# Layer-2 and layer-3 edge phases and the closing node phase: ScalarE issue order, and the residual add divided between VectorE and GpSimd

A Trainium2 kernel in raw Bass, reviewed for correctness before it was run.

## The reference

~~~python
import numpy as np
import jax
import jax.numpy as jnp
def _softmax(x, axis=-1):
    return jax.nn.softmax(x, axis=axis)
def _gelu(x):
    return jax.nn.gelu(x, approximate=True)
def _silu(x):
    return jax.nn.silu(x)
def _sigmoid(x):
    return jax.nn.sigmoid(x)
def _layernorm(x, axis=-1, eps=1e-05):
    m = jnp.mean(x, axis=axis, keepdims=True)
    v = jnp.var(x, axis=axis, keepdims=True)
    return (x - m) / jnp.sqrt(v + eps)
def _scatter_add(tgt, idx, src, axis=0):
    return tgt.at[idx].add(src)
def _segment_sum(src, seg, n):
    return jax.ops.segment_sum(src, seg, n)
kernel_name = 'mk_gnn_resnorm_d4_gnn_r32_349134'
def setup_inputs(seed: int=0):
    np.random.seed(seed)
    _w = jnp.asarray
    def _rec_inputs():
        import jax
        import jax.numpy as jnp
        _gk = jax.random.key(seed)
        x = -0.0006008 + 1.001 * jax.random.normal(jax.random.fold_in(_gk, 1), (50000, 256), jnp.float32)
        src = jax.random.randint(jax.random.fold_in(_gk, 2), (25000,), 0, 50000, jnp.int32)
        dst = jax.random.randint(jax.random.fold_in(_gk, 3), (25000,), 0, 50000, jnp.int32)
        _o = jnp.argsort(dst, stable=True)
        src = src[_o]
        dst = dst[_o]
        edge_attr_256 = 2.93046e-05 + 1.00006 * jax.random.normal(jax.random.fold_in(_gk, 13), (25000, 256), jnp.float32)
        edge_attr_64 = 0.000189758 + 1.00013 * jax.random.normal(jax.random.fold_in(_gk, 14), (25000, 64), jnp.float32)
        return (x, src, dst, edge_attr_256, edge_attr_64)
    x, src, dst, edge_attr_256, edge_attr_64 = _rec_inputs()
    def _L0_gnn_setup():
        import jax, jax.numpy as jnp
        import numpy as np
        N, E, D = (10000, 10000, 256)
        BN_EPS = 1e-05
        key = jax.random.key(seed)
        ks = jax.random.split(key, 9)
        x = jax.random.normal(ks[0], (N, D), dtype=jnp.float32)
        edge_index = jax.random.randint(ks[1], (2, E), 0, N, dtype=jnp.int64)
        edge_embed = jax.random.normal(ks[2], (E, D), dtype=jnp.float32)
        s = 1.0 / np.sqrt(D)
        W1 = jax.random.uniform(ks[3], (D, D), jnp.float32, -s, s)
        b1 = jax.random.uniform(ks[4], (D,), jnp.float32, -s, s)
        gamma = jnp.ones((D,), jnp.float32)
        beta = jnp.zeros((D,), jnp.float32)
        W2 = jax.random.uniform(ks[5], (D, D), jnp.float32, -s, s)
        b2 = jax.random.uniform(ks[6], (D,), jnp.float32, -s, s)
        eps = jnp.zeros((1,), jnp.float32)
        return {'x': x, 'edge_index': edge_index, 'edge_embed': edge_embed, 'W1': W1, 'b1': b1, 'gamma': gamma, 'beta': beta, 'W2': W2, 'b2': b2, 'eps': eps}
    _L0_gnn_all = _L0_gnn_setup()
    _L0_gnn_in = {k: v for k, v in _L0_gnn_all.items() if k in ('W1', 'b1', 'gamma', 'beta', 'W2', 'b2', 'eps')}
    del _L0_gnn_all
    def _L1_gnn_setup():
        import jax, jax.numpy as jnp
        import numpy as np
        N_NODES = 50000
        N_EDGES = 25000
        NODE_IN = 256
        EDGE_OUT = 64
        GLOBAL_IN = 128
        NODE_OUT = 256
        HIDDEN = 512
        N_GRAPHS = 64
        key = jax.random.key(seed)
        ks = jax.random.split(key, 8)
        x = jax.random.normal(ks[0], (N_NODES, NODE_IN), dtype=jnp.float32)
        edge_index = jax.random.randint(ks[1], (2, N_EDGES), 0, N_NODES, dtype=jnp.int64)
        edge_attr = jax.random.normal(ks[2], (N_EDGES, EDGE_OUT), dtype=jnp.float32)
        u = jax.random.normal(ks[3], (N_GRAPHS, GLOBAL_IN), dtype=jnp.float32)
        batch = jnp.sort(jax.random.randint(ks[4], (N_NODES,), 0, N_GRAPHS, dtype=jnp.int64))
        in_dim = NODE_IN + EDGE_OUT + GLOBAL_IN
        b1s = 1.0 / np.sqrt(in_dim)
        b2s = 1.0 / np.sqrt(HIDDEN)
        W1 = jax.random.uniform(ks[5], (in_dim, HIDDEN), dtype=jnp.float32, minval=-b1s, maxval=b1s)
        b1 = jnp.zeros((HIDDEN,), dtype=jnp.float32)
        W2 = jax.random.uniform(ks[6], (HIDDEN, NODE_OUT), dtype=jnp.float32, minval=-b2s, maxval=b2s)
        b2 = jnp.zeros((NODE_OUT,), dtype=jnp.float32)
        return {'x': x, 'edge_index': edge_index, 'edge_attr': edge_attr, 'u': u, 'batch': batch, 'W1': W1, 'b1': b1, 'W2': W2, 'b2': b2}
    _L1_gnn_all = _L1_gnn_setup()
    _L1_gnn_in = {k: v for k, v in _L1_gnn_all.items() if k in ('u', 'W1', 'b1', 'W2', 'b2')}
    del _L1_gnn_all
    def _L2_gnn_setup():
        import jax, jax.numpy as jnp
        import numpy as np
        N, E, IN_DIM, H, D = (50000, 25000, 256, 8, 32)
        ALPHA = 0.2
        key = jax.random.key(seed)
        ks = jax.random.split(key, 6)
        feat = jax.random.normal(ks[0], (N, IN_DIM), dtype=jnp.float32)
        src = jax.random.randint(ks[1], (E,), 0, N, dtype=jnp.int32)
        dst = jax.random.randint(ks[2], (E,), 0, N, dtype=jnp.int32)
        W = jax.random.normal(ks[3], (IN_DIM, H * D), dtype=jnp.float32) * 0.05
        attn_l = jax.random.normal(ks[4], (H, D), dtype=jnp.float32)
        attn_r = jax.random.normal(ks[5], (H, D), dtype=jnp.float32)
        return {'feat': feat, 'src': src, 'dst': dst, 'W': W, 'attn_l': attn_l, 'attn_r': attn_r}
    _L2_gnn_all = _L2_gnn_setup()
    _L2_gnn_in = {k: v for k, v in _L2_gnn_all.items() if k in ('W', 'attn_l', 'attn_r')}
    del _L2_gnn_all
    def _L3_gnn_setup():
        import jax, jax.numpy as jnp
        import numpy as np
        N_NODES = 50000
        N_EDGES = 25000
        F_IN = 256
        HEADS = 4
        C_OUT = 64
        NEG_SLOPE = 0.2
        key = jax.random.key(seed)
        k0, k1, k2, k3, k4, k5 = jax.random.split(key, 6)
        x = jax.random.normal(k0, (N_NODES, F_IN), dtype=jnp.float32)
        edge_index = jax.random.randint(k1, (2, N_EDGES), 0, N_NODES, dtype=jnp.int64)
        s = 1.0 / np.sqrt(F_IN)
        W = jax.random.uniform(k2, (HEADS * C_OUT, F_IN), minval=-s, maxval=s, dtype=jnp.float32)
        att_src = jax.random.normal(k3, (HEADS, C_OUT), dtype=jnp.float32) * 0.1
        att_dst = jax.random.normal(k4, (HEADS, C_OUT), dtype=jnp.float32) * 0.1
        bias = jnp.zeros((HEADS * C_OUT,), dtype=jnp.float32)
        return {'x': x, 'edge_index': edge_index, 'W': W, 'att_src': att_src, 'att_dst': att_dst, 'bias': bias}
    _L3_gnn_all = _L3_gnn_setup()
    _L3_gnn_in = {k: v for k, v in _L3_gnn_all.items() if k in ('W', 'att_src', 'att_dst', 'bias')}
    del _L3_gnn_all
    return {'x': x, 'src': src, 'dst': dst, 'edge_attr_256': edge_attr_256, 'edge_attr_64': edge_attr_64, 'L0_gnn_W1': _L0_gnn_in['W1'], 'L0_gnn_b1': _L0_gnn_in['b1'], 'L0_gnn_gamma': _L0_gnn_in['gamma'], 'L0_gnn_beta': _L0_gnn_in['beta'], 'L0_gnn_W2': _L0_gnn_in['W2'], 'L0_gnn_b2': _L0_gnn_in['b2'], 'L0_gnn_eps': _L0_gnn_in['eps'], 'L1_gnn_u': _L1_gnn_in['u'], 'L1_gnn_W1': _L1_gnn_in['W1'], 'L1_gnn_b1': _L1_gnn_in['b1'], 'L1_gnn_W2': _L1_gnn_in['W2'], 'L1_gnn_b2': _L1_gnn_in['b2'], 'L2_gnn_W': _L2_gnn_in['W'], 'L2_gnn_attn_l': _L2_gnn_in['attn_l'], 'L2_gnn_attn_r': _L2_gnn_in['attn_r'], 'L3_gnn_W': _L3_gnn_in['W'], 'L3_gnn_att_src': _L3_gnn_in['att_src'], 'L3_gnn_att_dst': _L3_gnn_in['att_dst'], 'L3_gnn_bias': _L3_gnn_in['bias']}
def reference(x, src, dst, edge_attr_256, edge_attr_64, L0_gnn_W1, L0_gnn_b1, L0_gnn_gamma, L0_gnn_beta, L0_gnn_W2, L0_gnn_b2, L0_gnn_eps, L1_gnn_u, L1_gnn_W1, L1_gnn_b1, L1_gnn_W2, L1_gnn_b2, L2_gnn_W, L2_gnn_attn_l, L2_gnn_attn_r, L3_gnn_W, L3_gnn_att_src, L3_gnn_att_dst, L3_gnn_bias):
    import jax
    import jax.numpy as jnp
    def _L0_gnn_ref(x, edge_index, edge_embed, W1, b1, gamma, beta, W2, b2, eps):
        import jax, jax.numpy as jnp
        import numpy as np
        N, E, D = (10000, 10000, 256)
        BN_EPS = 1e-05
        row, col = (edge_index[0], edge_index[1])
        msg = x[col] * edge_embed
        agg = jax.ops.segment_sum(msg, row, num_segments=x.shape[0])
        h = (1.0 + eps) * x + agg
        h1 = h @ W1 + b1
        mean = jnp.mean(h1, axis=0)
        var = jnp.mean(jnp.square(h1 - mean), axis=0)
        h1 = (h1 - mean) * jax.lax.rsqrt(var + BN_EPS) * gamma + beta
        h1 = jax.nn.relu(h1)
        return h1 @ W2 + b2
    def _L1_gnn_ref(x, edge_index, edge_attr, u, batch, W1, b1, W2, b2):
        import jax, jax.numpy as jnp
        import numpy as np
        N_NODES = 50000
        N_EDGES = 25000
        NODE_IN = 256
        EDGE_OUT = 64
        GLOBAL_IN = 128
        NODE_OUT = 256
        HIDDEN = 512
        N_GRAPHS = 64
        n = x.shape[0]
        src = edge_index[0]
        sums = jax.ops.segment_sum(edge_attr, src, num_segments=n)
        counts = jax.ops.segment_sum(jnp.ones((edge_attr.shape[0],), edge_attr.dtype), src, num_segments=n)
        edge_attr_agg = sums / jnp.maximum(counts, 1.0)[:, None]
        u_expanded = u[batch]
        combined = jnp.concatenate([x, edge_attr_agg, u_expanded], axis=1)
        h = jax.nn.relu(combined @ W1 + b1)
        return h @ W2 + b2
    def _L2_gnn_ref(feat, src, dst, W, attn_l, attn_r):
        import jax, jax.numpy as jnp
        import numpy as np
        N, E, IN_DIM, H, D = (50000, 25000, 256, 8, 32)
        ALPHA = 0.2
        n = feat.shape[0]
        ft = (feat @ W).reshape(n, H, D)
        a1 = jnp.einsum('nhd,hd->nh', ft, attn_l)
        a2 = jnp.einsum('nhd,hd->nh', ft, attn_r)
        e = jax.nn.leaky_relu(a1[src] + a2[dst], negative_slope=ALPHA)
        m = jax.ops.segment_max(e, dst, num_segments=n)
        ex = jnp.exp(e - m[dst])
        s = jax.ops.segment_sum(ex, dst, num_segments=n)
        alpha = ex / s[dst]
        msg = ft[src] * alpha[:, :, None]
        out = jax.ops.segment_sum(msg, dst, num_segments=n)
        return jax.nn.elu(out.reshape(n, H * D))
    def _L3_gnn_ref(x, edge_index, W, att_src, att_dst, bias):
        import jax, jax.numpy as jnp
        import numpy as np
        N_NODES = 50000
        N_EDGES = 25000
        F_IN = 256
        HEADS = 4
        C_OUT = 64
        NEG_SLOPE = 0.2
        N = x.shape[0]
        H, C = att_src.shape
        loops = jnp.arange(N, dtype=edge_index.dtype)
        src = jnp.concatenate([edge_index[0], loops])
        dst = jnp.concatenate([edge_index[1], loops])
        h = (x @ W.T).reshape(N, H, C)
        a_s = jnp.einsum('nhc,hc->nh', h, att_src)
        a_d = jnp.einsum('nhc,hc->nh', h, att_dst)
        e = jax.nn.leaky_relu(a_s[src] + a_d[dst], NEG_SLOPE)
        m = jax.ops.segment_max(e, dst, num_segments=N)
        m = jnp.where(jnp.isfinite(m), m, 0.0)
        p = jnp.exp(e - m[dst])
        denom = jax.ops.segment_sum(p, dst, num_segments=N)
        alpha = p / (denom[dst] + 1e-16)
        msg = alpha[:, :, None] * h[src]
        out = jax.ops.segment_sum(msg, dst, num_segments=N)
        out = out.reshape(N, H * C) + bias
        out = jax.nn.elu(out) + x
        return out
    edge_index = jnp.stack([src, dst])
    batch0 = jnp.zeros((50000,), jnp.int32)
    x = _layernorm(x + _L0_gnn_ref(x, edge_index, edge_attr_256, L0_gnn_W1, L0_gnn_b1, L0_gnn_gamma, L0_gnn_beta, L0_gnn_W2, L0_gnn_b2, L0_gnn_eps), axis=-1)
    x = _layernorm(x + _L1_gnn_ref(x, edge_index, edge_attr_64, L1_gnn_u, batch0, L1_gnn_W1, L1_gnn_b1, L1_gnn_W2, L1_gnn_b2), axis=-1)
    x = _layernorm(x + _L2_gnn_ref(x, src, dst, L2_gnn_W, L2_gnn_attn_l, L2_gnn_attn_r), axis=-1)
    x = _layernorm(x + _L3_gnn_ref(x, edge_index, L3_gnn_W, L3_gnn_att_src, L3_gnn_att_dst, L3_gnn_bias), axis=-1)
    return x
_drawn_inputs = setup_inputs
def setup_inputs(seed=0):
    import zlib
    import numpy as np
    out = dict(_drawn_inputs(seed))
    spreads = {'L0_gnn_gamma': (1.0, 0.2),
     'L0_gnn_beta': (0.0, 0.1),
     'L1_gnn_b1': (0.0, 0.1),
     'L1_gnn_b2': (0.0, 0.1),
     'L3_gnn_bias': (0.0, 0.1)}
    factors = {'L0_gnn_b1': 8.0, 'L2_gnn_attn_r': 2.764, 'L3_gnn_att_src': 3.07, 'L3_gnn_att_dst': 7.865}
    for name, (base, spread) in spreads.items():
        noise = np.random.default_rng([zlib.crc32(name.encode()), seed]).standard_normal(out[name].shape)
        drawn = base * np.exp(spread * noise) if base else spread * noise
        out[name] = jnp.asarray(drawn.astype(out[name].dtype))
    for name, factor in factors.items():
        out[name] = (out[name] * factor).astype(out[name].dtype)
    return out
~~~

## The kernel before

This version passed the check below.

Parts that the change does not touch are left out, as marked.

~~~python
import numpy as np
import concourse.bass as bass
from concourse import mybir
from contextlib import ExitStack
class Step:
    def __init__(self, s, b, n):
        self.s, self.b, self.n = s, b, n
    def plus(self, d):
        t = self.b + d
        return Step(self.s + d, t % 2, self.n + t // 2)
    def known(self):
        return isinstance(self.s, int)
def run_steps(eng, total, body, start=0, peel=2, tail=2):
    first, last = (start + peel + 1) // 2, (start + total - tail) // 2
    for s in range(start, 2 * first):
        body(Step(s, s % 2, s // 2))
    with eng.Fori(first, last) as n:
        body(Step(2 * n, 0, n))
        body(Step(2 * n + 1, 1, n))
    for s in range(2 * last, start + total):
        body(Step(s, s % 2, s // 2))
def at(s):
# ... lines 23 to 58 left out
def gnn_program(nc, x, src, dst, ea256, ea64,
# ... lines 60 to 63 left out
    ALU = mybir.AluOpType
    ACT = mybir.ActivationFunctionType
    AXX = mybir.AxisListType.X
    P = 128
    N, D = x.shape
    E, DE = ea64.shape
    HID = w1_1.shape[1]
    H2, H3 = al_2.shape[0], as_3.shape[0]
    FH = D // P
    KH = HID // P
    J = 4
    STEP = P * J
    BIG = 1.0e30
    LN_EPS = 1e-5
    SLOPE = 0.2
    NS = -(-N // STEP)
    NLAST = (N - (NS - 1) * STEP) // J
    ES = -(-E // STEP)
    ELAST = (E - (ES - 1) * STEP) // J
    assert (NS - 1) * STEP + NLAST * J == N and (ES - 1) * STEP + ELAST * J == E
    C = J * (-(-E // (P * J)))
    EFULL = E // C
    EREM = E - EFULL * C
    CS = C // J
    assert EFULL == P - 1 and EREM > 1
    TROWS = 3 * P * (-(-(N + J * P + 1) // (3 * P)))
    TW0 = D + DE + 4
    AW = 16
    TW = D + AW
    SC, MC = D, D + AW // 2
    tab0 = nc.dram_tensor("tab0", [TROWS, TW0], F32).ap()
    tab = nc.dram_tensor("tab", [N, TW], F32).ap()
    EP = P * C
    xd_d = nc.dram_tensor("xd_d", [EP, D], F32).ap()
    raw_d = nc.dram_tensor("raw_d", [EP, TW], F32).ap()
    xl_d = nc.dram_tensor("xl_d", [EP, D], F32).ap()
    fe_d = nc.dram_tensor("fe_d", [P * NS * J, 1], I32).ap()
    h1_d = nc.dram_tensor("h1_d", [NS, P, FH, STEP], F32).ap()
    x2_d = nc.dram_tensor("x2_d", [N, D], F32).ap()
    x3_d = nc.dram_tensor("x3_d", [N, D], F32).ap()
    WC = D + 2 * H3
# ... lines 105 to 113 left out
    with ctx:
        def sb(name, shape, dt=F32):
            return ctx.enter_context(nc.sbuf_tensor(name, shape, dt))
        def sem(name):
            return ctx.enter_context(nc.semaphore(name))
# ... lines 119 to 142 left out
        expo = sb("expo", [P, 2 * J])
        lneps = sb("lneps", [P, 2 * J])
        bnA = sb("bnA", [P, FH])
        bnB = sb("bnB", [P, FH])
        IDX = sb("IDX", [P, 4, C], I32)
# ... lines 148 to 154 left out
        NEG = sb("NEG", [P, CS, H2, J + 1])
        KEEP = sb("KEEP", [P, CS, H2, J + 1])
        FIRST = sb("FIRST", [P, C], I32)
        EID = sb("EID", [P, C], I32)
        FE = sb("FE", [P, NS * J], I32)
        CT = {L: sb(f"CT{L}", [P, P]) for L in (2, 3)}
# ... lines 161 to 164 left out
        ARENA = 32 * 1024
# ... lines 166 to 187 left out
        psum = ctx.enter_context(nc.psum_tensor("psum", [P, 8, 512], F32))
# ... lines 189 to 194 left out
        PHASES = []
# ... lines 196 to 204 left out
        NX, NC, NR, NGR, GRP = 3, 3, 19, 6, 6
        UNROLLED = NX * NC * ES
# ... lines 207 to 210 left out
        TRI = [j * (j + 1) // 2 * P for j in range(J + 1)]
# ... lines 212 to 227 left out
        NSLOT = NR + len(borrowed)
# ... lines 229 to 251 left out
        PADROW = N + J * P
        NFILL = TROWS // (3 * P)
        FILL = 12
# ... lines 255 to 338 left out
        def p1_gpsimd(pool):
# ... lines 340 to 361 left out
            pool.memset(expo[:, :], -0.5).then_inc(s_c["id"], 1)
            pool.memset(lneps[:, :], LN_EPS).then_inc(s_c["id"], 1)
            pool.wait_ge(q["idx"], 64)
            def gather(i):
# ... lines 366 to 523 left out
        HEAD = NS - 6
        NHEAD, NREST = HEAD * STEP, N - HEAD * STEP
        tA = take([FH, 1])
        p2_end = cursor[0]
        MEAN = 2 * FH + 6
        p2 = {k: sem(f"p2_{k}") for k in ("h", "tr", "hT", "mm", "h1", "st", "fin", "sq")}
        NB = 4
# ... lines 531 to 533 left out
        USES = [(NS + NB - 1 - b) // NB for b in range(NB)]
# ... lines 535 to 556 left out
        def p2_vector(v):
# ... lines 558 to 597 left out
            v.wait_ge(r["fin"], MEAN)
            v.tensor_scalar(tA, mvb[:, :, 1:2], LN_EPS, None, ALU.add).then_inc(r["fin"], 1)
            v.wait_ge(r["sq"], 1)
            v.tensor_tensor(out=bnA[:, :], in0=tA[:, :, 0], in1=colv[:, 1, :], op=ALU.mult).then_inc(r["fin"], 1)
# ... lines 602 to 666 left out
        class Norm:
            def __init__(self, sems):
                self.st = take([J, 6])
                self.mv = take([J, 2])
                self.ve = take([J])
                self.rs = take([J])
                self.hold = take([1])
                self.s = sems
            def stats(self, v, k, r):
                for j in range(J):
                    v.bn_stats(self.st[:, j, :], r[:, j, :]).then_inc(self.s["st"], 1)
                wait(v, self.s["ve"], k.s)
                v.wait_ge(self.s["st"], J * (k.s + 1))
                v.memset(self.hold, 0.0)
                for j in range(J):
                    v.bn_aggr(self.mv[:, j, :], self.st[:, j, :]).then_inc(self.s["mv"], 1)
            def rstd(self, pool, k):
                pool.wait_ge(self.s["mv"], J * (k.s + 1))
                pool.tensor_tensor(out=self.ve, in0=self.mv[:, :, 1], in1=lneps[:, 0:J], op=ALU.add).then_inc(self.s["ve"], 1)
                wait(pool, self.s["y"], J * k.s)
                pool.wait_ge(self.s["ve"], k.s + 1)
                pool.tensor_tensor(out=self.rs, in0=self.ve, in1=expo[:, 0:J], op=ALU.pow).then_inc(self.s["rs"], 1)
            def scale(self, v, k, r, y):
                v.wait_ge(self.s["rs"], k.s + 1)
# ... lines 691 to 707 left out
        lonec = take([2, J])
        lnA = Norm({k: sem(f"lnA_{k}") for k in ("st", "mv", "ve", "rs", "y")})
        lnB = Norm({k: sem(f"lnB_{k}") for k in ("st", "mv", "ve", "rs", "y")})
        p3 = {k: sem(f"p3_{k}") for k in ("y", "xb", "mmA", "rA", "mx", "rc", "em", "tr", "T", "hidw", "hidr",
                                          "x1b", "mmB", "rB")}
# ... lines 713 to 719 left out
        LATE = 8
# ... lines 721 to 726 left out
        BA, BT, BR, BB = 0, 2, 3, 6
        HB = (BR, BR + 1, BR + 2, BA + 1)
# ... lines 729 to 874 left out
        def p3_vector(v):
# ... lines 876 to 894 left out
            def second(k):
# ... lines 896 to 906 left out
                for j in range(J):
# ... lines 908 to 913 left out
                    elif j == 2:
                        v.wait_ge(lonely["lvar"], 3 * k.s + 2)
                        v.tensor_scalar(lonev[:, k.b, :], lone[:, 1, :], 0.25, 0.25 * LN_EPS, ALU.mult, ALU.add).then_inc(lonely["lvar"], 1)
                    v.tensor_scalar(x2[:, k.b, j, :], x1b[:, k.b, j, :], lnB.mv[:, j, 0:1], lnB.rs[:, j:j + 1],
                                    ALU.subtract, ALU.mult).then_inc(lnB.s["y"], 1)
# ... lines 919 to 992 left out
        NG = 4
        AHEAD = 3
        F0, NF = 2, 6
        NEGATE, QUARTER = -1.0, 0.25
# ... lines 997 to 1055 left out
        e2 = {k: Signal(sem(f"e2_{k}")) for k in
              ("tab", "rowd", "zero", "head", "hrow", "ev", "chain", "eL", "M", "d", "w", "s", "tail", "cf", "B", "A", "S", "xc",
               "mn", "ex", "u", "r", "nm", "end", "spread", "top", "wx", "wT", "old", "z", "wf", "new", "fix", "fixed")}
        e2.update(tr=Signal(p2["tr"], NS), mm=Signal(p2["mm"], FH * NS), st=Signal(lnA.s["st"], J * NS), mv=Signal(lnA.s["mv"], J * NS),
                  ve=Signal(lnA.s["ve"], NS), rs=Signal(lnA.s["rs"], NS), y=Signal(lnA.s["y"], J * NS))
        e2_gs = [Signal(e1_xg[b], 16 * J * sum(min(GRP, ES - GRP * h) for h in range(b, -(-ES // GRP), NGR))) for b in range(NG)]
        e2_gd = [Signal(n_x[b], 16 * USES[b]) for b in range(NG)]
# ... lines 1063 to 1065 left out
        CHAIN = 6
# ... lines 1067 to 1095 left out
        def e2_gpsimd(pool):
# ... lines 1097 to 1104 left out
            def scatter(s, j):
                c = J * s + j
                wait(pool, e2["y"], c + 1)
                pool.indirect_dma_start(out=x3_d[:, :], out_offset=bass.IndirectOffsetOnAxis(ap=IDX[:, 2, c:c + 1], axis=0),
                                        in_=y2[:, s % NG, j, :], in_offset=None, bounds_check=N - 1, oob_is_err=False).then_inc(e2_sc[s % NG].sem, 16)
            def rstd(n, ve, neg, rs, nm, busy):
                wait(pool, e2["ve"], 2 * n + 2)
                wait(pool, e2["y"], busy)
                pool.tensor_tensor(out=rs, in0=ve, in1=expo[:, 0:ve.shape[1]], op=ALU.pow).then_inc(e2["rs"].sem, 1)
                wait(pool, e2["rs"], n + 1)
                pool.tensor_tensor(out=nm, in0=neg, in1=rs, op=ALU.mult).then_inc(e2["nm"].sem, 1)
# ... lines 1116 to 1181 left out
            for h in range(H2):
                done = pe.transpose(psum[:, F0 + h // 4, (h % 4) * P:(h % 4 + 1) * P], zb2[:, h, :], ident[:, :])
            done.then_inc(e2["spread"].sem, 1)
            wait(pe, e2["wT"], 1)
            for h in range(H2):
                pe.matmul(psum[:, F0 + 2, h * (D // H2):(h + 1) * (D // H2)], wT2[:, h, :], endrow2[:, h * (D // H2):(h + 1) * (D // H2)], start=True, stop=True)
            for h in range(H2):
                done = pe.matmul(psum[:, F0 + 3, h:h + 1], wT2[:, h, :], endrow2[:, SC2 + h:SC2 + h + 1], start=True, stop=True)
            done.then_inc(e2["spread"].sem, 1)
        def e2_scalar(act):
            def ev(s, j):
                wait(act, e2["tr"], J * s + j + 1)
                wait(act, e2["mm"], J * s + j - 1)
                act.activation(xT2[:, j % 2, :, :], psum[:, j % 2, :].rearrange("p (i n) -> p i n", n=P), ACT.Copy).then_inc(e2["ev"].sem, 1)
            def ex(s):
                wait(act, e2["d"], 2 * (s + 1))
                wait(act, e2["cf"], 3 * (s - 1))
                act.activation(ww2[:, 2 * (s % 2):2 * (s % 2) + 2, :, 1:J + 1], dd2, ACT.Exp).then_inc(e2["w"].sem, 1)
            def tail(s):
                wait(act, e2["s"], s + 1)
                wait(act, e2_rw[s % NG], 16 * (s // NG))
                act.activation(row2[:, s % NG, :, D:TW].rearrange("p j (t h) -> p t j h", t=2),
                               ms2[:, s % 2, :, :, 1:J + 1].rearrange("p t h j -> p t j h"), ACT.Copy).then_inc(e2["tail"].sem, 1)
            def relu_exp(n, rows, out, u):
                wait(act, e2["u"], u)
                act.activation(out, rows, ACT.Relu, scale=-1.0).then_inc(e2["mn"].sem, 1)
                wait(act, e2["mn"], n + 1)
                act.activation(out, out, ACT.Exp, scale=-1.0).then_inc(e2["ex"].sem, 1)
            def normed(s):
                wait(act, e2["nm"], s + 1)
                wait(act, e2_xl[s % NG], 16 * (s // NG))
                wait(act, e2_sc[s % NG], 16 * J * (s // NG))
                for j in range(J):
                    act.activation(y2[:, s % NG, j, :], rr2[:, s % 2, j, :], ACT.Identity, bias=nm2[:, s % 2, j:j + 1],
                                   scale=rs2[:, s % 2, j:j + 1]).then_inc(e2["y"].sem, 1)
            wait(act, e2["zero"], 5)
            for j in range(J):
                ev(0, j)
            for s in range(CS):
                ex(s)
                if s + 1 < CS:
                    for j in range(J):
                        ev(s + 1, j)
                if s > 0:
                    normed(s - 1)
                tail(s)
                wait(act, e2["S"], J * (s + 1))
                relu_exp(s, row2[:, s % NG, :, 0:D], un2, s)
            wait(act, e2["top"], 3)
            act.activation(zb2, zb2, ACT.Exp).then_inc(e2["wx"].sem, 1)
            normed(CS - 1)
            wait(act, e2["spread"], 2)
            act.activation(wT2, psum[:, F0:F0 + H2 // 4, :].rearrange("p a (h n) -> p (a h) n", n=P), ACT.Copy).then_inc(e2["wT"].sem, 1)
            wait(act, e2["z"], 2)
            act.activation(wf2, df2, ACT.Exp).then_inc(e2["wf"].sem, 1)
            wait(act, e2["new"], 9)
            relu_exp(CS, newrow2, fixy2, CS)
        TABS = 26
        def e2_vector(v):
            t = [0]
            def link(ins):
                t[0] += 1
                ins.then_inc(e2["tab"].sem, 1)
                wait(v, e2["tab"], t[0])
            for a in (row2[:, NG - 1, J - 1, :], adx2, ee2, ms2, ww2):
                v.memset(a, 0.0).then_inc(e2["zero"].sem, 1)
            wait(v, e2["rowd"], 1)
            link(v.tensor_scalar(pick, psum[:, 7, 0:P], dF[:, C - 1:C], None, ALU.is_equal))
            link(v.tensor_tensor(out=CT[3][:, :], in0=pick, in1=upper[:, :], op=ALU.mult))
            v.memset(gap2, 0.0).then_inc(e2["rowd"].sem, 1)
            link(v.tensor_reduce(few[:, 0:1], CT[3][:, :], AXX, ALU.max))
            link(v.tensor_scalar(CT[3][:, :], CT[3][:, :], -1.0, BIG, ALU.add, ALU.mult))
            link(v.tensor_tensor(out=few[:, 1:2], in0=dF[:, 0:1], in1=dF[:, C - 1:C], op=ALU.not_equal))
            link(v.tensor_tensor(out=few[:, 1:2], in0=few[:, 1:2], in1=firF[:, 0:1], op=ALU.max))
            link(v.tensor_tensor(out=few[:, 1:2], in0=few[:, 0:1], in1=few[:, 1:2], op=ALU.mult))
            link(v.scalar_tensor_tensor(out=few[:, 2:3], in0=dF[:, C - 1:C], scalar=trash, in1=few[:, 1:2], op0=ALU.subtract, op1=ALU.mult))
            link(v.tensor_scalar(fixs[3][:, :], few[:, 2:3], trash, None, ALU.add))
            link(v.tensor_scalar(fixg[3][:, :], dF[:, C - 1:C], float(N - 1), None, ALU.min))
            link(v.tensor_scalar(same0, dF[:, :], dF[:, 0:1], None, ALU.is_equal))
            link(v.tensor_reduce(few[:, 3:4], same0, AXX, ALU.add))
            link(v.scalar_tensor_tensor(out=fixk[:, :], in0=few[:, 3:4], scalar=-1.0, in1=EID[:, 0:1], op0=ALU.add, op1=ALU.add))
# ... lines 1263 to 1309 left out
            def settle(s):
                c, b = s % NG, s % 2
                wait(v, e2["ex"], s + 1)
                wait(v, e2["S"], J * (s + 1))
                wait(v, e2["y"], J * (s - 1))
# ... lines 1315 to 1322 left out
                wait(v, e2["st"], J * (s + 1))
                wait(v, e2["ve"], 2 * s)
                v.memset(gap2, 0.0)
                for j in range(J):
                    v.bn_aggr(mv2[:, j, :], st2[:, j, :]).then_inc(e2["mv"].sem, 1)
                wait(v, e2["mv"], J * (s + 1))
                wait(v, e2["nm"], s)
                v.tensor_scalar(ve2, mv2[:, :, 1], QUARTER, QUARTER * LN_EPS, ALU.mult, ALU.add).then_inc(e2["ve"].sem, 1)
                v.tensor_scalar(neg2, mv2[:, :, 0], NEGATE, None, ALU.mult).then_inc(e2["ve"].sem, 1)
            def sums_rows(s):
                b, c = s % 2, s % NG
# ... lines 1334 to 1405 left out
            v.tensor_tensor(out=newrow2, in0=newrow2, in1=tO2, op=ALU.add).then_inc(e2["new"].sem, 1)
            wait(v, e2["ex"], CS + 1)
            v.scalar_tensor_tensor(out=tO2, in0=fixy2, scalar=-1.0, in1=newrow2, op0=ALU.add, op1=ALU.max).then_inc(e2["new"].sem, 1)
            wait(v, e2["new"], 10)
# ... lines 1410 to 1416 left out
            wait(v, e2["nm"], CS)
            v.tensor_scalar(ve2[:, 0:1], mv2[:, 0, 1:2], QUARTER, QUARTER * LN_EPS, ALU.mult, ALU.add).then_inc(e2["ve"].sem, 1)
            v.tensor_scalar(neg2[:, 0:1], mv2[:, 0, 0:1], NEGATE, None, ALU.mult).then_inc(e2["ve"].sem, 1)
            wait(v, e2["nm"], CS + 1)
            v.tensor_scalar(fixy2, tO2, rs2[:, 0, 0:1], nm2[:, 0, 0:1], ALU.mult, ALU.add).then_inc(e2["fix"].sem, 1)
# ... lines 1422 to 1459 left out
        NXT, NTT = 8, 4
        l_x = [e2_rw[b].after(16 * turns(b)) for b in range(NG)] + [Signal(sem(f"l_x{b}")) for b in range(NXT - NG)]
        def e3_sync(sp):
            slots = xl_d.rearrange("(p c j) d -> c p j d", p=P, j=J)
            for s in range(CS):
# ... lines 1465 to 1467 left out
                else:
                    sp.dma_start(xd3[:, s % NG, :, :], slots[CS - 1 - s, :, :, :]).then_inc(e3_gd[s % NG].sem, 16)
            for s in range(NXT):
                l_rows(sp, beat(s, NXT))
        def e3_gpsimd(pool):
            pool.indirect_dma_start(out=xd3[:, 0, J - 1, :], out_offset=None, in_=x3_d[:, :],
# ... lines 1474 to 1504 left out
        def e3_tensor(pe):
# ... lines 1506 to 1530 left out
                    elif s + 1 < CS:
                        tr(s + 1, 0)
                    mm(s, i)
            HD = D // H3
            wait(pe, e3["end"], 3)
            for h in range(H3):
                done = pe.matmul(psum[:, 0, h * P:(h + 1) * P], endrow3[:, MC3 + h:MC3 + h + 1].to_broadcast([P, P]), ident[:, :],
                                 start=True, stop=True)
            done.then_inc(e3["spread"].sem, 1)
            wait(pe, e3["wx"], 1)
            for h in range(H3):
                done = pe.transpose(psum[:, F0, h * P:(h + 1) * P], zb3[:, h, :], ident[:, :])
            done.then_inc(e3["spread"].sem, 1)
            wait(pe, e3["wT"], 1)
            for h in range(H3):
                pe.matmul(psum[:, F0 + 2, h * HD:(h + 1) * HD], wT3[:, h, :], endrow3[:, h * HD:(h + 1) * HD], start=True, stop=True)
            for h in range(H3):
                pe.matmul(psum[:, F0 + 3, h:h + 1], wT3[:, h, :], endrow3[:, SC3 + h:SC3 + h + 1], start=True, stop=True)
            for h in range(H3):
                done = pe.matmul(psum[:, F0 + 2, D + h:D + h + 1], wT3[:, h, :], endrow3[:, WC3 + h:WC3 + h + 1], start=True, stop=True)
            done.then_inc(e3["spread"].sem, 1)
        def e3_scalar(act):
            def ev(s, i):
                wait(act, e3["tr"], J * s + i + 1)
                wait(act, e3["mm"], J * s + i - 1)
                act.activation(xT3[:, i % 2, :, :], psum[:, i % 2, :].rearrange("p (i n) -> p i n", n=P), ACT.Copy).then_inc(e3["ev"].sem, 1)
            def ex(s):
                wait(act, e3["d"], 3 * (s + 1))
                wait(act, e3["cf"], 3 * (s - 1))
                act.activation(ww3[:, s % 2, :, :, 1:J + 1], dd3, ACT.Exp).then_inc(e3["w"].sem, 1)
            def tail(s):
                wait(act, e3["om"], s + 1)
                wait(act, e3_sc[s % NG], 16 * J * (s // NG))
                act.activation(fin3[:, s % NG, :, D:D + 3 * H3].rearrange("p j (t h) -> p t j h", t=3),
                               ms3[:, s % 2, :, :, 1:J + 1].rearrange("p t h j -> p t j h"), ACT.Copy).then_inc(e3["tail"].sem, 1)
            wait(act, e3["zero"], 10)
            for i in range(J):
                ev(0, i)
            for s in range(CS):
                ex(s)
                if s + 1 < CS:
                    for i in range(J):
                        ev(s + 1, i)
                tail(s)
            wait(act, e3["top"], 3)
            act.activation(zb3, zb3, ACT.Exp).then_inc(e3["wx"].sem, 1)
            wait(act, e3["spread"], 2)
            act.activation(wT3, psum[:, F0, :].rearrange("p (h n) -> p h n", n=P), ACT.Copy).then_inc(e3["wT"].sem, 1)
            wait(act, e3["z"], 2)
            act.activation(wf3, df3, ACT.Exp).then_inc(e3["wf"].sem, 1)
        def e3_vector(v):
            for a in (row3[:, 1, J - 1, :], adx3, ee3, ms3, ww3, ws3, cf3, om3, fin3[:, 0:NG // 2, :, D:TW], fin3[:, NG // 2:NG, :, D:TW]):
                v.memset(a, 0.0).then_inc(e3["zero"].sem, 1)
            wait(v, e3["zero"], 10)
            def chain(s):
                b, g = s % 2, CS - 1 - s
                tops = ms3[:, b, 1, :, :]
                for h in range(2):
                    wait(v, e3["mm"], J * s + 2 * h + 2)
                    v.scalar_tensor_tensor(out=adx3[:, b, :, cols(h)], in0=KEEP3[:, g, :, cols(h)], scalar=0.5,
                                           in1=byhead(psum[:, pair(s, h), D + H3:D + 2 * H3]), op0=ALU.is_lt, op1=ALU.mult).then_inc(e3["chain"].sem, 1)
                v.tensor_copy(adx3[:, b, :, 0], adx3[:, 1 - b, :, J]).then_inc(e3["chain"].sem, 1)
                v.tensor_copy(ee3[:, b, :, 0], ms3[:, 1 - b, 1, :, J]).then_inc(e3["chain"].sem, 1)
                wait(v, e3["s"], s - 1)
                v.tensor_copy(ws3[:, b, :, 0], ms3[:, 1 - b, 0, :, J]).then_inc(e3["chain"].sem, 1)
                wait(v, e3["om"], s - 1)
                v.tensor_copy(om3[:, b, :, 0], ms3[:, 1 - b, 2, :, J]).then_inc(e3["chain"].sem, 1)
                wait(v, e3["chain"], 7 * s + 3)
                scan(v, adx3[:, b, :, :], KEEP3[:, g, :, :], adx3[:, b, :, :], ALU.mult, ALU.add).then_inc(e3["chain"].sem, 1)
                for h in range(2):
                    v.tensor_copy(es3[:, :, 2 * h:2 * h + 2], byhead(psum[:, pair(s, h), D + 2 * H3:D + 3 * H3])).then_inc(e3["self"].sem, 1)
                wait(v, e3["chain"], 7 * s + 7)
                for h in range(2):
                    v.tensor_tensor(out=l13[:, :, 2 * h:2 * h + 2], in0=byhead(psum[:, pair(s, h), D:D + H3]), in1=adx3[:, b, :, cols(h)], op=ALU.add).then_inc(e3["eL"].sem, 1)
                wait(v, e3["self"], 4 * s + 2)
                v.scalar_tensor_tensor(out=es3, in0=es3, scalar=SLOPE, in1=es3, op0=ALU.mult, op1=ALU.max).then_inc(e3["self"].sem, 1)
                wait(v, e3["eL"], 4 * s + 2)
                v.scalar_tensor_tensor(out=ee3[:, b, :, cur], in0=l13, scalar=SLOPE, in1=l13, op0=ALU.mult, op1=ALU.max).then_inc(e3["eL"].sem, 1)
                wait(v, e3["self"], 4 * s + 3)
                v.tensor_tensor(out=es3, in0=es3, in1=SELF3[:, g, :, :], op=ALU.add).then_inc(e3["self"].sem, 1)
                wait(v, e3["self"], 4 * s + 4)
# ... lines 1612 to 1698 left out
            wait(v, e3["new"], 5)
            v.reciprocal(sn3, sn3).then_inc(e3["new"].sem, 1)
            wait(v, e3["new"], 6)
            v.tensor_tensor(out=wf3, in0=wf3, in1=sn3.rearrange("p (a h) -> p a h", a=1).to_broadcast([P, 2, H3]), op=ALU.mult).then_inc(e3["new"].sem, 1)
            wait(v, e3["new"], 7)
            v.tensor_tensor(out=split(newrow3[:, 0:D], H3), in0=split(psum[:, F0 + 2, 0:D], H3), in1=heads(wf3[:, 0, :], H3), op=ALU.mult).then_inc(e3["new"].sem, 1)
            v.tensor_tensor(out=newrow3[:, WC3:WC3 + H3], in0=psum[:, F0 + 2, D:D + H3], in1=wf3[:, 0, :], op=ALU.mult).then_inc(e3["new"].sem, 1)
            v.tensor_tensor(out=split(tO3[:, 0:D], H3), in0=split(oldrow3[:, 0:D], H3), in1=heads(wf3[:, 1, :], H3), op=ALU.mult).then_inc(e3["new"].sem, 1)
            v.tensor_tensor(out=tO3[:, WC3:WC3 + H3], in0=oldrow3[:, WC3:WC3 + H3], in1=wf3[:, 1, :], op=ALU.mult).then_inc(e3["new"].sem, 1)
            wait(v, e3["new"], 11)
            v.tensor_tensor(out=newrow3[:, 0:D], in0=newrow3[:, 0:D], in1=tO3[:, 0:D], op=ALU.add).then_inc(e3["new"].sem, 1)
            wait(v, e3["new"], 12)
            v.tensor_tensor(out=newrow3[:, WC3:WC3 + H3], in0=newrow3[:, WC3:WC3 + H3], in1=tO3[:, WC3:WC3 + H3], op=ALU.add).then_inc(e3["fix"].sem, 1)
        fresh()
        HD3 = D // H3
        PER = 8
        l_tt = take([NTT, J, TW])
        l_pr = take([2, J, D])
        l_sum = take([2, J, D])
        l_ex = take([4, J, D])
        l_y = take([4, J, D])
        l_xT = take([2, FH, STEP])
        l_st = take([J, 6])
        l_mv = take([J, 2])
        l_ve = take([J])
        l_neg = take([2, J])
        l_rs = take([2, J])
        l_nm = take([2, J])
        l_gap = take([1])
        cursor[0] = max(cursor[0], e3_end)
        l_xt = take([NXT, J, D])
        lp = dict(tr=e3["tr"].after(J * CS), mm=e3["mm"].after(J * CS), xT=e3["ev"].after(J * CS), mn=e2["mn"].after(CS + 1), ex=e2["ex"].after(CS + 1),
                  u=e2["u"].after(CS), r=e2["r"].after(CS), st=e2["st"].after(J * CS), mv=e2["mv"].after(J * CS), ve=e2["ve"].after(2 * CS + 2),
                  rs=e2["rs"].after(CS + 1), nm=e2["nm"].after(CS + 1), y=e2["y"].after(J * CS))
        lp.update({k: Signal(sem(f"l_{k}")) for k in ("pr", "t")})
        l_t = [e3_gd[b].after(16 * turns(b)) for b in range(NG)]
        l_w = [e2_xl[b].after(16 * turns(b)) for b in range(NG)]
        def l_rows(sp, k):
            b = k.slot(NXT)
            wait(sp, lp["r"], k.s - NXT + 1)
            a, n = node_view(x3_d, k)
            sp.dma_start(l_xt[0:n, b, :, :], a).then_inc(l_x[b].sem, 16)
        def l_sync(sp):
            def tables(k):
                b = k.slot(NTT)
                wait(sp, lp["t"], k.s - NTT + 1)
                a, n = node_view(tab, k)
                sp.dma_start(l_tt[0:n, b, :, :], a).then_inc(l_t[b].sem, 16)
            for s in range(NTT):
                tables(beat(s, PER))
            def body(k):
                if live(k.plus(NTT), NS):
                    tables(k.plus(NTT))
                if not (k.known() and k.s == 0) and live(k.plus(NXT - 1), NS):
                    l_rows(sp, k.plus(NXT - 1))
            run_beats(sp, NS, body, PER, tail=NXT)
            for b in range(4):
                wait(sp, l_w[b], 16 * ((NS + 3 - b) // 4))
        def l_tensor(pe):
            def tr(k):
                c = (0, 6)[k.slot(2)]
                wait(pe, l_x[k.slot(NXT)], 16 * (k.turn(NXT) + 1))
                wait(pe, lp["xT"], FH * (k.s - 1))
                for f in range(FH):
                    for j in range(J):
                        done = pe.transpose(psum[:, c + f, j * P:(j + 1) * P], l_xt[:, k.slot(NXT), j, f * P:(f + 1) * P], ident[:, :])
                done.then_inc(lp["tr"].sem, 1)
            def mm(k):
                c = 2 + 2 * k.slot(2)
                wait(pe, lp["xT"], FH * (k.s + 1))
                wait(pe, lp["pr"], k.s - 1)
                for j in range(J):
                    for f in range(FH):
                        done = pe.matmul(psum[:, c + j // 2, (j % 2) * D:(j % 2 + 1) * D], l_xT[:, k.slot(2), f, j * P:(j + 1) * P], Wg[3][:, f, 0:D],
                                         start=(f == 0), stop=(f == FH - 1))
                done.then_inc(lp["mm"].sem, 1)
            tr(beat(0, PER))
            tr(beat(1, PER))
            def body(k):
# ... lines 1778 to 1781 left out
        def l_scalar(act):
# ... lines 1783 to 1788 left out
            def relu_exp(k):
                b = k.slot(4)
                wait(act, lp["t"], k.s + 1)
                wait(act, lp["y"], J * (k.s - 3))
                act.activation(l_ex[:, b, :, :], l_sum[:, k.slot(2), :, :], ACT.Relu, scale=-1.0).then_inc(lp["mn"].sem, 1)
                wait(act, lp["mn"], k.s + 1)
                act.activation(l_ex[:, b, :, :], l_ex[:, b, :, :], ACT.Exp, scale=-1.0).then_inc(lp["ex"].sem, 1)
            def normed(k):
                b = k.slot(4)
                wait(act, lp["nm"], k.s + 1)
                wait(act, l_w[b], 16 * k.turn(4))
                for j in range(J):
                    act.activation(l_y[:, b, j, :], l_ex[:, b, j, :], ACT.Identity, bias=l_nm[:, k.slot(2), j:j + 1],
                                   scale=l_rs[:, k.slot(2), j:j + 1]).then_inc(lp["y"].sem, 1)
            def store(k):
                b = k.slot(4)
                wait(act, lp["y"], J * (k.s + 1))
                a, n = node_view(out, k)
                act.dma_start(a, l_y[0:n, b, :, :]).then_inc(l_w[b].sem, 16)
            evac(beat(0, PER))
            evac(beat(1, PER))
            def body(k):
                relu_exp(k)
                if live(k.plus(2), NS):
                    evac(k.plus(2))
                if not (k.known() and k.s < 3):
                    store(k.plus(-3))
                if not (k.known() and k.s < 2):
                    normed(k.plus(-2))
            run_beats(act, NS, body, PER, peel=PER)
            for s in range(NS - 2, NS):
                store(beat(s - 1, PER))
                normed(beat(s, PER))
            store(beat(NS - 1, PER))
        def l_gpsimd(pool):
            def total(k):
                b = k.slot(2)
                wait(pool, lp["pr"], k.s + 1)
                wait(pool, lp["u"], k.s - 1)
                pool.tensor_tensor(out=l_sum[:, b, :, :], in0=l_pr[:, b, :, :], in1=l_tt[:, k.slot(NTT), :, 0:D], op=ALU.add).then_inc(lp["t"].sem, 1)
            def residual(k):
                b = k.slot(4)
                wait(pool, lp["u"], k.s + 1)
                pool.tensor_tensor(out=l_ex[:, b, :, :], in0=l_ex[:, b, :, :], in1=l_xt[:, k.slot(NXT), :, :], op=ALU.add).then_inc(lp["r"].sem, 1)
            def rstd(k):
                b = k.slot(2)
                wait(pool, lp["ve"], 2 * k.s + 2)
                wait(pool, lp["y"], J * (k.s - 1))
                pool.tensor_tensor(out=l_rs[:, b, :], in0=l_ve, in1=expo[:, 0:J], op=ALU.pow).then_inc(lp["rs"].sem, 1)
                wait(pool, lp["rs"], k.s + 1)
                pool.tensor_tensor(out=l_nm[:, b, :], in0=l_neg[:, b, :], in1=l_rs[:, b, :], op=ALU.mult).then_inc(lp["nm"].sem, 1)
            def body(k):
                total(k)
                if not (k.known() and k.s < 1):
                    residual(k.plus(-1))
                if not (k.known() and k.s < 2):
                    rstd(k.plus(-2))
            run_beats(pool, NS, body, PER, peel=PER)
            residual(beat(NS - 1, PER))
            rstd(beat(NS - 2, PER))
            rstd(beat(NS - 1, PER))
        def l_vector(v):
            def weighted(k):
                b, c = k.slot(2), 2 + 2 * k.slot(2)
                wait(v, lp["mm"], k.s + 1)
                wait(v, l_t[k.slot(NTT)], 16 * (k.turn(NTT) + 1))
                wait(v, lp["t"], k.s - 1)
                v.tensor_tensor(out=l_pr[:, b, :, :].rearrange("p j (h c) -> p j h c", h=H3),
                                in0=psum[:, c:c + 2, :].rearrange("p a (j h c) -> p (a j) h c", j=2, h=H3),
                                in1=l_tt[:, k.slot(NTT), :, WC3:WC3 + H3].rearrange("p j (h a) -> p j h a", a=1).to_broadcast([P, J, H3, HD3]),
                                op=ALU.mult).then_inc(lp["pr"].sem, 1)
            def unit(k):
                wait(v, lp["ex"], k.s + 1)
                v.scalar_tensor_tensor(out=l_ex[:, k.slot(4), :, :], in0=l_ex[:, k.slot(4), :, :], scalar=-1.0, in1=l_sum[:, k.slot(2), :, :],
                                       op0=ALU.add, op1=ALU.max).then_inc(lp["u"].sem, 1)
            def stats(k):
                wait(v, lp["r"], k.s + 1)
                wait(v, lp["mv"], J * k.s)
                for j in range(J):
                    v.bn_stats(l_st[:, j, :], l_ex[:, k.slot(4), j, :]).then_inc(lp["st"].sem, 1)
                wait(v, lp["st"], J * (k.s + 1))
                v.memset(l_gap, 0.0)
                for j in range(J):
                    v.bn_aggr(l_mv[:, j, :], l_st[:, j, :]).then_inc(lp["mv"].sem, 1)
                wait(v, lp["mv"], J * (k.s + 1))
                wait(v, lp["rs"], k.s)
                v.tensor_scalar(l_ve, l_mv[:, :, 1], LN_EPS, None, ALU.add).then_inc(lp["ve"].sem, 1)
                wait(v, lp["nm"], k.s - 1)
                v.tensor_scalar(l_neg[:, k.slot(2), :], l_mv[:, :, 0], -1.0, None, ALU.mult).then_inc(lp["ve"].sem, 1)
            def body(k):
                weighted(k)
                if not (k.known() and k.s < 1):
                    unit(k.plus(-1))
                if not (k.known() and k.s < 2):
                    stats(k.plus(-2))
            run_beats(v, NS, body, PER, peel=PER)
            unit(beat(NS - 1, PER))
            stats(beat(NS - 2, PER))
            stats(beat(NS - 1, PER))
        PHASES.append((e2_sync, e2_scalar, e2_gpsimd, e2_vector, e2_tensor))
        PHASES.append((e3_sync, e3_scalar, e3_gpsimd, e3_vector, e3_tensor))
        PHASES.append((l_sync, l_scalar, l_gpsimd, l_vector, l_tensor))
        def everything(eng, which):
            for n, phase in enumerate(PHASES):
                phase[which](eng)
                barrier(eng, n + 1, which)
        @block.sync
        def _(sp):
            everything(sp, 0)
        @block.scalar
        def _(act):
            everything(act, 1)
        @block.gpsimd
        def _(pool):
            everything(pool, 2)
        @block.vector
        def _(v):
            everything(v, 3)
        @block.tensor
        def _(pe):
            everything(pe, 4)
_INS = ["x", "src", "dst", "edge_attr_256", "edge_attr_64",
        "L0_gnn_W1", "L0_gnn_b1", "L0_gnn_gamma", "L0_gnn_beta", "L0_gnn_W2", "L0_gnn_b2", "L0_gnn_eps",
        "L1_gnn_u", "L1_gnn_W1", "L1_gnn_b1", "L1_gnn_W2", "L1_gnn_b2",
        "L2_gnn_W", "L2_gnn_attn_l", "L2_gnn_attn_r",
        "L3_gnn_W", "L3_gnn_att_src", "L3_gnn_att_dst", "L3_gnn_bias"]
def kernel(**inputs):
# ... lines 1916 to 1921 left out
    for name in _INS:
        a = np.ascontiguousarray(inputs[name])
        arrays[f"in_{name}"] = a
        args.append(nc.dram_tensor(f"in_{name}", a.shape, mb.dt.from_np(a.dtype), kind="ExternalInput").ap())
    out = nc.dram_tensor("out_x", inputs["x"].shape, mb.dt.float32, kind="ExternalOutput").ap()
# ... lines 1927 to 1930 left out
~~~

## The change

The change shortens the critical engine in three phases. In both attention edge phases, ScalarE evacuates the first two transposes of step s+1 before it computes the exponentials of step s, so TensorE gets its next operand earlier. In the closing node phase, the residual add is halved: VectorE adds rows 0 to J/2 right after the ELU, GpSimd adds the rest, and both count on `lp["r"]`, whose waits are doubled. The LayerNorm epsilon add becomes a `tensor_tensor` with the constant tile `lneps`.

~~~diff
--- before.py
+++ after.py
@@ -1217,11 +1217,12 @@
             wait(act, e2["zero"], 5)
             for j in range(J):
                 ev(0, j)
             for s in range(CS):
-                ex(s)
-                if s + 1 < CS:
-                    for j in range(J):
+                for j in range(J):
+                    if j == J // 2:
+                        ex(s)
+                    if s + 1 < CS:
                         ev(s + 1, j)
                 if s > 0:
                     normed(s - 1)
                 tail(s)
@@ -1566,11 +1567,12 @@
             wait(act, e3["zero"], 10)
             for i in range(J):
                 ev(0, i)
             for s in range(CS):
-                ex(s)
-                if s + 1 < CS:
-                    for i in range(J):
+                for i in range(J):
+                    if i == J // 2:
+                        ex(s)
+                    if s + 1 < CS:
                         ev(s + 1, i)
                 tail(s)
             wait(act, e3["top"], 3)
             act.activation(zb3, zb3, ACT.Exp).then_inc(e3["wx"].sem, 1)
@@ -1734,9 +1736,9 @@
         l_t = [e3_gd[b].after(16 * turns(b)) for b in range(NG)]
         l_w = [e2_xl[b].after(16 * turns(b)) for b in range(NG)]
         def l_rows(sp, k):
             b = k.slot(NXT)
-            wait(sp, lp["r"], k.s - NXT + 1)
+            wait(sp, lp["r"], 2 * (k.s - NXT + 1))
             a, n = node_view(x3_d, k)
             sp.dma_start(l_xt[0:n, b, :, :], a).then_inc(l_x[b].sem, 16)
         def l_sync(sp):
             def tables(k):
@@ -1828,9 +1830,9 @@
                 pool.tensor_tensor(out=l_sum[:, b, :, :], in0=l_pr[:, b, :, :], in1=l_tt[:, k.slot(NTT), :, 0:D], op=ALU.add).then_inc(lp["t"].sem, 1)
             def residual(k):
                 b = k.slot(4)
                 wait(pool, lp["u"], k.s + 1)
-                pool.tensor_tensor(out=l_ex[:, b, :, :], in0=l_ex[:, b, :, :], in1=l_xt[:, k.slot(NXT), :, :], op=ALU.add).then_inc(lp["r"].sem, 1)
+                pool.tensor_tensor(out=l_ex[:, b, J // 2:J, :], in0=l_ex[:, b, J // 2:J, :], in1=l_xt[:, k.slot(NXT), J // 2:J, :], op=ALU.add).then_inc(lp["r"].sem, 1)
             def rstd(k):
                 b = k.slot(2)
                 wait(pool, lp["ve"], 2 * k.s + 2)
                 wait(pool, lp["y"], J * (k.s - 1))
@@ -1860,10 +1862,13 @@
             def unit(k):
                 wait(v, lp["ex"], k.s + 1)
                 v.scalar_tensor_tensor(out=l_ex[:, k.slot(4), :, :], in0=l_ex[:, k.slot(4), :, :], scalar=-1.0, in1=l_sum[:, k.slot(2), :, :],
                                        op0=ALU.add, op1=ALU.max).then_inc(lp["u"].sem, 1)
+                wait(v, lp["u"], k.s + 1)
+                v.tensor_tensor(out=l_ex[:, k.slot(4), 0:J // 2, :], in0=l_ex[:, k.slot(4), 0:J // 2, :], in1=l_xt[:, k.slot(NXT), 0:J // 2, :],
+                                op=ALU.add).then_inc(lp["r"].sem, 1)
             def stats(k):
-                wait(v, lp["r"], k.s + 1)
+                wait(v, lp["r"], 2 * k.s + 2)
                 wait(v, lp["mv"], J * k.s)
                 for j in range(J):
                     v.bn_stats(l_st[:, j, :], l_ex[:, k.slot(4), j, :]).then_inc(lp["st"].sem, 1)
                 wait(v, lp["st"], J * (k.s + 1))
@@ -1871,9 +1876,9 @@
                 for j in range(J):
                     v.bn_aggr(l_mv[:, j, :], l_st[:, j, :]).then_inc(lp["mv"].sem, 1)
                 wait(v, lp["mv"], J * (k.s + 1))
                 wait(v, lp["rs"], k.s)
-                v.tensor_scalar(l_ve, l_mv[:, :, 1], LN_EPS, None, ALU.add).then_inc(lp["ve"].sem, 1)
+                v.tensor_tensor(out=l_ve, in0=l_mv[:, :, 1], in1=lneps[:, 0:J], op=ALU.add).then_inc(lp["ve"].sem, 1)
                 wait(v, lp["nm"], k.s - 1)
                 v.tensor_scalar(l_neg[:, k.slot(2), :], l_mv[:, :, 0], -1.0, None, ALU.mult).then_inc(lp["ve"].sem, 1)
             def body(k):
                 weighted(k)
~~~

## The check

The check is the build for the chip, then a run in the instruction-level simulator with its race detector on. The run must end, and the outputs must be finite and agree with the reference within bounds. The ways it can end:

A. it passes
B. a data race: two accesses to the same memory (SBUF, PSUM or DRAM) that nothing orders, a PSUM bank conflict among them
C. a semaphore race: a wait that different increments can meet, or an increment or clear that is not ordered with a wait and can change what the wait sees
D. deadlock or hang: instructions wait on each other for ever, whether the build finds the cycle, the simulator stops, or the run times out
E. NaN or inf turns up in an output or on the way
F. wrong values: finite, but they differ from the reference by more than the check allows
G. a read of memory that was never written or still holds another tile's data, or an access out of bounds
H. the build refuses the kernel: no space, an operand or instruction that the hardware rules do not allow, or a check of the builder such as low-precision accumulation
I. the chip stops the program with an error

## The review, before the run

**Riskiest: `lp["r"]` now has two producers.**

Pool `residual(k)` increments it once and vector `unit(k)` increments it once. `stats(k)` waits with `wait(v, lp["r"], 2 * k.s + 2)`. That is right only if the first 2k+2 increments are exactly both halves of beats 0..k.

The vector body runs `weighted(k)`, `unit(k-1)`, `stats(k-2)`, so `unit` is one beat ahead of `stats`. At body(2), `unit(0)` and `unit(1)` have supplied two vector increments. `stats(0)` waits for 2, so vector alone can meet it with no pool increment at all.

In general, before `stats(k-2)` vector has given k increments and the wait asks for 2k-2. Only k-2 pool increments are needed, which is `residual(0..k-3)`. `residual(k-2)` writes `l_ex[:, b, J // 2:J, :]`, which `bn_stats` then reads, and it is not required.

**Does another chain close the gap?**

`unit(k-1)` waits for `ex(k-1)`, which waits for `t` at k, that is pool `total(k-1)`. Pool's body(k-1) is `total(k-1)`, then `residual(k-2)`, so the needed add is issued after the op that the chain covers. `weighted(k)` waits only for `t` at k-1. The `y`, `nm` and `rs` waits concern older beats. Nothing closes it.

On timing, the half add probably finishes while ScalarE does its Relu and Exp passes, so values may well come out right. The order is still not guaranteed, and one wait can be met by different sets of increments.

**The same count guards `l_xt`.**

`wait(sp, lp["r"], 2 * (k.s - NXT + 1))` is meant to show that both halves of beat k-8 are read. A vector increment from a later beat can replace pool's, so the DMA may refill a slot that `residual(k-8)` still reads. Two semaphores, or a pool count of its own, would be needed. The old single-producer count was sound.

**ScalarE reordering in the edge phases.**

- `ev(s+1,0)` and `ev(s+1,1)` wait for `mm` at 4s+3 and 4s+4. Layer 3's `chain(s)` already needs 4s+4 before the `d` that `ex(s)` waits for. Layer 2's chain is not shown; its exponent also covers all J columns. No new cycle.
- `tr(s+1,1)` needs its gathered rows, prefetched with `AHEAD = 3`, its loaded rows, and the evacuation of `(s,3)`, which precedes it in ScalarE order.
- `ev(s+1,2)` needs `mm(s+1,0)` and still comes after `ex(s)`, as before.
- At s = CS-1 only `ex` runs, once, at j = 2. The counts of `ev` and `w` are unchanged.
- `ev` uses `psum` banks 0 and 1 and `xT`; `ex` uses `dd` and `ww`. They share no buffer.

**Other checks in the closing phase.**

- The vector and pool halves of `l_ex` are disjoint. Both follow `u` at k+1, and vector waits for that count itself before its in-place add.
- Vector's read of `l_xt` is ordered after the load through `l_x`, `tr`, `xT`, `mm`, `pr`, `t` and `ex`.
- Prefetch in `e3_sync` has targets at or below zero relative to the base (k.s ≤ 7), so doubling them is harmless.
- `lneps[:, 0:J]` holds `LN_EPS`, was filled in phase 1, and matches the [P, J] shape. The value is the same.
- Total `r` increments are 2·98 = 196, so the last `stats` wait can be met.
- No new space, PSUM write or dtype is involved.

**Least trust:** the `r` wait in `stats`, first at `stats(0)`. The ambiguity lies in the wait itself, before any access it fails to protect, so a semaphore report is likelier than a plain data race.

A 8%, B 20%, C 66%, D 2%, E 0.5%, F 2%, G 0.5%, H 0.5%, I 0.5%

Forecast: C

## The result

The version failed with a semaphore race.

~~~text
SemaphoreRace: DVE (I-25475) increments semaphore 220:e2_r from 51 to 52 and is not ordered after SP (I-1196)'s wait for it >= 51, which can be met by Pool (I-13807) (incremented it to 51) and also by this update: on hardware the wait may pass after either.
~~~

## The repair

A later version passed the same check. Against the failing version:

~~~diff
--- before.py
+++ after.py
@@ -1726,24 +1726,25 @@
         l_neg = take([2, J])
         l_rs = take([2, J])
         l_nm = take([2, J])
         l_gap = take([1])
         cursor[0] = max(cursor[0], e3_end)
         l_xt = take([NXT, J, D])
         lp = dict(tr=e3["tr"].after(J * CS), mm=e3["mm"].after(J * CS), xT=e3["ev"].after(J * CS), mn=e2["mn"].after(CS + 1), ex=e2["ex"].after(CS + 1),
                   u=e2["u"].after(CS), r=e2["r"].after(CS), st=e2["st"].after(J * CS), mv=e2["mv"].after(J * CS), ve=e2["ve"].after(2 * CS + 2),
                   rs=e2["rs"].after(CS + 1), nm=e2["nm"].after(CS + 1), y=e2["y"].after(J * CS))
-        lp.update({k: Signal(sem(f"l_{k}")) for k in ("pr", "t")})
+        lp.update({k: Signal(sem(f"l_{k}")) for k in ("pr", "t", "half")})
         l_t = [e3_gd[b].after(16 * turns(b)) for b in range(NG)]
         l_w = [e2_xl[b].after(16 * turns(b)) for b in range(NG)]
         def l_rows(sp, k):
             b = k.slot(NXT)
-            wait(sp, lp["r"], 2 * (k.s - NXT + 1))
+            wait(sp, lp["r"], k.s - NXT + 1)
+            wait(sp, lp["half"], k.s - NXT + 1)
             a, n = node_view(x3_d, k)
             sp.dma_start(l_xt[0:n, b, :, :], a).then_inc(l_x[b].sem, 16)
         def l_sync(sp):
             def tables(k):
                 b = k.slot(NTT)
                 wait(sp, lp["t"], k.s - NTT + 1)
                 a, n = node_view(tab, k)
                 sp.dma_start(l_tt[0:n, b, :, :], a).then_inc(l_t[b].sem, 16)
             for s in range(NTT):
@@ -1859,21 +1860,22 @@
                                 in0=psum[:, c:c + 2, :].rearrange("p a (j h c) -> p (a j) h c", j=2, h=H3),
                                 in1=l_tt[:, k.slot(NTT), :, WC3:WC3 + H3].rearrange("p j (h a) -> p j h a", a=1).to_broadcast([P, J, H3, HD3]),
                                 op=ALU.mult).then_inc(lp["pr"].sem, 1)
             def unit(k):
                 wait(v, lp["ex"], k.s + 1)
                 v.scalar_tensor_tensor(out=l_ex[:, k.slot(4), :, :], in0=l_ex[:, k.slot(4), :, :], scalar=-1.0, in1=l_sum[:, k.slot(2), :, :],
                                        op0=ALU.add, op1=ALU.max).then_inc(lp["u"].sem, 1)
                 wait(v, lp["u"], k.s + 1)
                 v.tensor_tensor(out=l_ex[:, k.slot(4), 0:J // 2, :], in0=l_ex[:, k.slot(4), 0:J // 2, :], in1=l_xt[:, k.slot(NXT), 0:J // 2, :],
-                                op=ALU.add).then_inc(lp["r"].sem, 1)
+                                op=ALU.add).then_inc(lp["half"].sem, 1)
             def stats(k):
-                wait(v, lp["r"], 2 * k.s + 2)
+                wait(v, lp["half"], k.s + 1)
+                wait(v, lp["r"], k.s + 1)
                 wait(v, lp["mv"], J * k.s)
                 for j in range(J):
                     v.bn_stats(l_st[:, j, :], l_ex[:, k.slot(4), j, :]).then_inc(lp["st"].sem, 1)
                 wait(v, lp["st"], J * (k.s + 1))
                 v.memset(l_gap, 0.0)
                 for j in range(J):
                     v.bn_aggr(l_mv[:, j, :], l_st[:, j, :]).then_inc(lp["mv"].sem, 1)
                 wait(v, lp["mv"], J * (k.s + 1))
                 wait(v, lp["rs"], k.s)
~~~

## Which parts matter

Each of these was run through the same check:

- only the part of the repair at lines 1735 to 1735 (from `lp.update({k: Signal(sem(f"l_{k}")) for k in ("pr", "t")})`) of the failing version: failed with a semaphore race, as before
- the repair without its part at lines 1740 to 1740 (from `wait(sp, lp["r"], 2 * (k.s - NXT + 1))`) of the failing version: deadlocked ("DeadlockException: Deadlock detected! / simulate(): machine quiescent with 5 timeline(s) still parked — deadlock: /   core 0 I-1212: parked on SemWait { wait: SyncWait { sync_type: semaphore, id: 220, ant_name: Some("e2_r"), wait_mode: sem_ge_imm, wait_value: Some(59), wait_reg: None }, receive_overhead_ns: 0 }")
- the repair without its part at lines 1868 to 1870 (from `op=ALU.add).then_inc(lp["r"].sem, 1)`) of the failing version: failed with a semaphore race ("SemaphoreRace: SP (I-1196) waits for semaphore $220 e2_r >= 50, which can be met by DVE (I-25469) (incremented it to 50) and also by Pool (I-13809) (incremented it to 51): on hardware the wait may pass after either.")

## Why

**The fault.** After the change `lp["r"]` has two producers on different engines. Pool's `residual(k)` still ends in `.then_inc(lp["r"].sem, 1)`, and VectorE's half add in `unit(k)` now ends in the same increment. The waits were doubled: `wait(sp, lp["r"], 2 * (k.s - NXT + 1))` in `l_rows` and `wait(v, lp["r"], 2 * k.s + 2)` in `stats`. A doubled count fixes only the sum. It does not say that each engine gave its share.

**The numbers in the message.** E is 25000 and a step is 512, so CS is 49. `r=e2["r"].after(CS)` therefore starts the phase at 49. With NXT at 8, the first row load in `l_sync` is beat 8, whose wait is 49 + 2·1 = 51. It refills slot 0 of `l_xt`, which beat 0 used.

The increments can be counted out.
- `residual(0)` and `residual(1)` wait for `u` at 1 and 2. `unit(0)`'s half add precedes `unit(1)` in VectorE order.
- Pool's increment to 51 therefore cannot be `residual(1)` with `unit(0)`'s half add still uncounted. It is `residual(0)`, and the increment to 50 is `unit(0)`'s half add.
- The next VectorE increment, 51 to 52, is `unit(1)`'s half add.

Nothing orders `unit(1)`'s half add after the SP wait, nor after `residual(0)`. It reaches back through `ex` and `t` to pool's `total(1)`, and pool issues `residual(0)` after `total(1)`. So 51 can be reached by `unit(0)` with `residual(0)`, or by `unit(0)` with `unit(1)`. In the second case SP may overwrite slot 0 while `residual(0)` still reads rows J/2 to J of it.

The `stats` wait has the same hole: `stats(0)` also waits for 51, and VectorE alone supplies two increments before it. The message names the SP wait. No run isolates the `stats` wait.

**The repair.** VectorE's increment moves to a new semaphore `half`, and both consumers wait for `half` and `r` separately with undoubled counts. In this phase each semaphore then has one producer, in program order, so each count names definite adds. This is a cure, not a silencing: `l_xt` is refilled, and `bn_stats` reads, only after both halves of that beat are done.

**What the partial runs decide.**
- Declaring `half` alone changes nothing. The race stays as before.
- Without the part that moves the increment and rewrites the `stats` waits, the race remains. SP then waits for 50, which VectorE's increment to 50 or Pool's to 51 can meet.
- Without the `l_rows` part the run deadlocks, because only pool increments `r` while SP still asks for doubled counts. Waiting for 59 is 49 + 10, which is `l_rows` of beat 12, in SP's body 5. It needs `residual(9)`. Pool's body 10 puts `total(10)` before `residual(9)`, and `total(10)` needs `weighted(10)`, which needs `tables(10)`. SP issues `tables(10)` in body 6, after the parked wait. Pool can reach only 58, and the cycle closes.

Both working parts are needed, and they need the declaration.

**Not involved.** The new position of `ex(s)` in both edge phases, the `lneps` operand and VectorE's own wait on `u` are unchanged in the version that passes.

**Unsettled.** No run shows whether the bad order would occur on hardware or give wrong values.

## On a chip

It could do harm: if `unit(1)`'s half add counts before `residual(0)` finishes, SP may reload `l_xt` slot 0 under pool's read, or `bn_stats` may read rows without the residual, giving finite wrong values with no error. This rests on the code and on the Trainium skill's "Trainium Architecture — The Big Picture", which says the engines run independently and synchronise only through semaphores. The ScalarE passes in between may make the bad order rare, but nothing here measures that, and no hardware run is shown.

## The review in hindsight

The review named the fault and chose the right letter. The deciding step was to count increments per engine instead of in total: "`stats(0)` waits for 2, so vector alone can meet it with no pool increment at all." It then followed the one chain that might have closed the gap and found that pool issues `total(k-1)` before `residual(k-2)`, so the needed add lies after the op that the chain covers.

It also described the hazard behind the wait that the tool reported: "A vector increment from a later beat can replace pool's, so the DMA may refill a slot that `residual(k-8)` still reads."

One small flaw is the ranking. The place of least trust was given as "the `r` wait in `stats`, first at `stats(0)`", while the tool stopped on SP's wait in `l_rows`. Both waits resolve to 51, the SP one at beat 8, so working out that number would have put the two side by side. The remedy it offered, two semaphores, is the one that passed.

## What to carry to other kernels

When work that one engine signalled is split between two engines, do not keep one semaphore and double the wait: a sum cannot tell whose increments arrived if either producer can run a trip ahead. Count for each producer every increment that nothing orders after the wait, nor after the increments the wait is meant to count, and see whether the threshold still forces the other's share. The Trainium skill's "DMA: Bandwidth & Descriptors" describes the same hazard for two DMAs in flight that share one semaphore, and asks for one semaphore per in-flight slot. When the semaphore is then split, undo every doubled wait, since one left behind deadlocked here, and make each consumer of both halves wait on both semaphores.
